# A change to a kernel

A Trainium2 kernel in Tile for eight cores. Each change is traced through the code before it is run; then its result is given, and at the end why.

## The inputs

From the reference program:

~~~python
kernel_name = 'mk_decoder_postln_d1_seqx_r8_ae8476'
~~~

The reference program's inputs, by name, type and shape, before any split over the cores:

~~~text
x: bfloat16 [16, 56, 128]
ctx_1024: bfloat16 [16, 1500, 128]
mask_1x1xSxS2_ff0: bfloat16 [1, 1, 56, 1500]
L0_attn_Wq: bfloat16 [128, 128]
L0_attn_bq: bfloat16 [128]
L0_attn_Wk: bfloat16 [128, 128]
L0_attn_bk: bfloat16 [128]
L0_attn_Wv: bfloat16 [128, 128]
L0_attn_bv: bfloat16 [128]
L0_attn_Wo: bfloat16 [128, 128]
L0_attn_bo: bfloat16 [128]
L0_attn_slopes: bfloat16 [16]
L0_xattn_Wq: bfloat16 [128, 128]
L0_xattn_bq: bfloat16 [128]
L0_xattn_Wk: bfloat16 [128, 128]
L0_xattn_bk: bfloat16 [128]
L0_xattn_Wv: bfloat16 [128, 128]
L0_xattn_bv: bfloat16 [128]
L0_xattn_Wo: bfloat16 [128, 128]
L0_xattn_bo: bfloat16 [128]
L0_ffn_shared_w1: bfloat16 [512, 128]
L0_ffn_shared_b1: bfloat16 [512]
L0_ffn_shared_w2: bfloat16 [128, 512]
L0_ffn_shared_b2: bfloat16 [128]
L0_ffn_router_w: bfloat16 [8, 128]
L0_ffn_router_b: bfloat16 [8]
L0_ffn_spec_w1: bfloat16 [8, 512, 128]
L0_ffn_spec_b1: bfloat16 [8, 512]
L0_ffn_spec_w2: bfloat16 [8, 128, 512]
L0_ffn_spec_b2: bfloat16 [8, 128]
~~~

## The kernel

This version passes the check below.

~~~python
import math
import ml_dtypes
import numpy as np
import concourse.bass as bass
import concourse.tile as tile
from concourse import mybir
BF = mybir.dt.bfloat16
F32 = mybir.dt.float32
AF = mybir.ActivationFunctionType
ALU = mybir.AluOpType
AX = mybir.AxisListType
NB = 2
Q = 56
TOK = NB * Q
D = 128
KT = 12
KP = 125
SK = 1500
NE = 8
FF = 512
REM = 12
EPS = 1e-5
GROUPS = [list(range(8))]
CORES = ("core_a", "core_b", "hbm")
def input_shard_spec():
    return {
        "x": (CORES, None, None),
        "ctx_1024": (CORES, None, None),
        "L0_ffn_spec_w1": (CORES, None, None),
        "L0_ffn_spec_w2": (CORES, None, None),
    }
def _tables():
    p = np.arange(128)
    own = ((p[:, None] % 64) // 8 == np.arange(8)[None, :]).astype(np.float32)
    kpos = np.zeros((128, 64), np.float32)
    lim = np.zeros((128, 2), np.float32)
    for base in (0, 64):
        kpos[base, :Q] = np.arange(Q) - (Q - 1)
        kpos[base + 1, :Q] = np.arange(Q)
        lim[base, 1] = 3e38
        lim[base + 1, 0] = -3e38
    m4 = ((p[:, None] % 32) // 8 == np.arange(4)[None, :]).astype(np.float32)
    eq = (p[:, None] % 64 == np.arange(Q)[None, :]).astype(np.float32)
    bt = np.concatenate([np.eye(128, dtype=np.float32), own, kpos, lim, m4, eq], axis=1)
    return bt.astype(ml_dtypes.bfloat16)
def kernel(tc, ins, outs):
    nc = tc.nc
    PE, DVE, ACT, POOL, SP = nc.tensor, nc.vector, nc.scalar, nc.gpsimd, nc.sync
    ins = {k: v[tuple(slice(None) for _ in v.shape)] for k, v in ins.items()}
    out = outs[0][:, :, :]
    bt_np = _tables()
    bt_d = nc.inline_tensor(bt_np, name="bt_tab")
    NBT = bt_np.shape[1]
    with (
        tc.sbuf_pool(name="cst", bufs=1) as cst,
        tc.sbuf_pool(name="wrk", bufs=1) as wrk,
        tc.sbuf_pool(name="prob", bufs=3) as prob,
        tc.manual_schedule(),
    ):
        psA_cm = tc.psum_pool(name="psA", bufs=1)
        psA = psA_cm.__enter__()
        def bank(slot, name, dtype=F32):
            return psA.tile([128, 512] if dtype == F32 else [128, 1024], dtype, name=name, tag=f"a{slot}", bufs=1)
        bt = cst.tile([128, NBT], BF, name="bt")
        x_sb = cst.tile([TOK, D], BF, name="x_sb")
        w1 = [cst.tile([128, D], BF, name=f"w1_{i}") for i in range(4)]
        w2 = [cst.tile([128, D], BF, name=f"w2_{i}") for i in range(4)]
        ctxT = [cst.tile([128, SK], BF, name=f"ctxT{b}") for b in range(NB)]
        ctxr = cst.tile([NB * REM, D], BF, name="ctxr")
        bcol = [cst.tile([128, 1], BF, name=f"bcol{i}") for i in range(6)]
        sl = cst.tile([128, 8], BF, name="sl")
        msk = cst.tile([Q, SK], BF, name="msk")
        mskt = cst.tile([128, 2 * KP], BF, name="mskt")
        rtw = cst.tile([NE, D], BF, name="rtw")
        shw1 = cst.tile([128, 4, D], BF, name="shw1")
        shw2 = cst.tile([128, FF], BF, name="shw2")
        spw1 = cst.tile([128, 4, D], BF, name="spw1")
        spw2 = cst.tile([128, FF], BF, name="spw2")
        zrow = cst.tile([128, 3, D], BF, name="zrow")
        b2m = cst.tile([128, D], BF, name="b2m")
        b1r = cst.tile([128, D], BF, name="b1r")
        ones = cst.tile([128, 32], BF, name="ones")
        one0 = cst.tile([128, TOK], BF, name="one0")
        epsc = cst.tile([128, 1], F32, name="epsc")
        mhalf = cst.tile([128, 1], F32, name="mhalf")
        xT = wrk.tile([128, NB, 64], BF, name="xT")
        v1 = wrk.tile([128, 16, NB, 9], BF, name="v1")
        combp = wrk.tile([128, 128], BF, name="combp")
        SP.dma_start(out=x_sb[:], in_=ins["x"].rearrange("b q d -> (b q) d"))
        ACT.dma_start(out=bt[:], in_=bt_d[:, :])
        SP.dma_start(out=w1[0][:], in_=ins["L0_attn_Wq"])
        ACT.dma_start(out=w1[1][:], in_=ins["L0_attn_Wk"])
        ACT.preload_act_table_set("natural_log_exp_and_others")
        SP.dma_start(out=w1[2][:], in_=ins["L0_attn_Wv"])
        SP.dma_start(out=w2[1][:], in_=ins["L0_xattn_Wk"])
        SP.dma_start_transpose(out=ctxT[0][:, :SK - REM], in_=ins["ctx_1024"][0, :SK - REM])
        ACT.dma_start(out=w1[3][:], in_=ins["L0_attn_Wo"])
        ACT.dma_start(out=w2[2][:], in_=ins["L0_xattn_Wv"])
        SP.dma_start(out=ctxr[:], in_=ins["ctx_1024"][:, SK - REM:])
        SP.dma_start(out=w2[0][:], in_=ins["L0_xattn_Wq"])
        SP.dma_start(out=msk[:], in_=ins["mask_1x1xSxS2_ff0"][0, 0])
        SP.dma_start_transpose(out=ctxT[1][:, :SK - REM], in_=ins["ctx_1024"][1, :SK - REM])
        SP.dma_start(out=spw1[:], in_=ins["L0_ffn_spec_w1"][0].rearrange("(c p) d -> p c d", c=4))
        SP.dma_start(out=spw2[:], in_=ins["L0_ffn_spec_w2"][0])
        SP.dma_start(out=shw1[:], in_=ins["L0_ffn_shared_w1"].rearrange("(c p) d -> p c d", c=4))
        SP.dma_start(out=shw2[:], in_=ins["L0_ffn_shared_w2"])
        SP.dma_start(out=w2[3][:], in_=ins["L0_xattn_Wo"])
        for r in range(2):
            SP.dma_start(out=mskt[64 * r:64 * r + Q], in_=ins["mask_1x1xSxS2_ff0"][0, 0, :, SK - 2 * KP:])
        def bias_col(i, n):
            POOL.dma_start(out=bcol[i][:], in_=ins[n].unsqueeze(1))
        for r in range(2):
            POOL.dma_start(out=sl[64 * r:64 * r + 64, :],
                           in_=ins["L0_attn_slopes"][8 * r:8 * r + 8].unsqueeze(0).to_broadcast([64, 8]))
        bias_col(0, "L0_attn_bq")
        bias_col(1, "L0_attn_bk")
        slr = cst.tile([128, 8, Q], BF, name="slr")
        lim = bt[:, 200:202]
        POOL.tensor_scalar(out=slr[:], in0=sl[:].unsqueeze(2).to_broadcast([128, 8, Q]), scalar1=lim[:, 0:1],
                           scalar2=lim[:, 1:2], op0=ALU.max, op1=ALU.min)
        bias_col(3, "L0_xattn_bk")
        bias_col(2, "L0_attn_bv")
        bias_col(4, "L0_xattn_bq")
        bias_col(5, "L0_xattn_bv")
        DVE.memset(xT[:], 0.0)
        DVE.memset(v1[:], 0.0)
        for b in range(NB):
            DVE.memset(v1[64 * b:64 * b + Q, :, b, 8:9], 1.0)
        DVE.memset(epsc[:], EPS)
        DVE.memset(one0[:], 0.0)
        DVE.memset(one0[0:1, :], 1.0)
        DVE.memset(zrow[:], 0.0)
        DVE.memset(b1r[:], 0.0)
        DVE.memset(b2m[:], 0.0)
        DVE.memset(combp[:], 0.0)
        DVE.memset(combp[:, 8:9], 1.0)
        DVE.memset(ones[:], 1.0)
        DVE.memset(mhalf[:], -0.5)
        for i, n in enumerate(["L0_attn_bo", "L0_xattn_bo"]):
            POOL.dma_start(out=zrow[0:1, i], in_=ins[n].unsqueeze(0))
        POOL.dma_start(out=b2m[0:8], in_=ins["L0_ffn_spec_b2"])
        POOL.dma_start(out=b2m[8:9], in_=ins["L0_ffn_shared_b2"].unsqueeze(0))
        POOL.dma_start(out=zrow[0:1, 2, :NE], in_=ins["L0_ffn_router_b"].unsqueeze(0))
        POOL.dma_start(out=rtw[:], in_=ins["L0_ffn_router_w"])
        POOL.dma_start(out=b1r[0:4], in_=ins["L0_ffn_shared_b1"].rearrange("(c p) -> c p", c=4))
        POOL.dma_start(out=b1r[4:36], in_=ins["L0_ffn_spec_b1"].rearrange("e (c p) -> (e c) p", c=4))
        o = 0
        ident = bt[:, o:o + 128]; o += 128
        own8 = bt[:, o:o + 8]; o += 8
        kpos = bt[:, o:o + 64]; o += 64
        lim = bt[:, o:o + 2]; o += 2
        m4 = bt[:, o:o + 4]; o += 4
        eq = bt[:, o:o + Q]; o += Q
        def ln_stats(r, name):
            st = wrk.tile([TOK, 6], F32, name=name + "_st")
            mv = wrk.tile([TOK, 2], F32, name=name + "_mv")
            DVE.bn_stats(out=st[:], in_=r)
            DVE.bn_aggr(out=mv[:], in_=st[:])
            return mv
        def rstd_act(mv, name):
            rs = wrk.tile([TOK, 1], F32, name=name + "_rs")
            lv = wrk.tile([TOK, 1], F32, name=name + "_lv")
            ACT.activation(out=lv[:], in_=mv[:, 1:2], func=AF.Ln, bias=epsc[:TOK, 0:1])
            ACT.activation(out=rs[:], in_=lv[:], func=AF.Exp, scale=-0.5)
            return rs
        def rstd_pool(mv, name):
            rs = wrk.tile([TOK, 1], F32, name=name + "_rs")
            ve = wrk.tile([TOK, 1], F32, name=name + "_ve")
            DVE.tensor_scalar(out=ve[:], in0=mv[:, 1:2], scalar1=EPS, scalar2=None, op0=ALU.add)
            POOL.tensor_tensor(out=rs[:], in0=ve[:], in1=mhalf[:TOK], op=ALU.pow)
            return rs
        def normalise(mv, rs, r, o):
            DVE.tensor_scalar(out=o, in0=r, scalar1=mv[:, 0:1], scalar2=rs[:, 0:1], op0=ALU.subtract, op1=ALU.mult)
        def w_T(slot, w, name, evict):
            pt = bank(slot, name + "_p", BF)
            PE.transpose(pt[:, :D], w[:], ident)
            t = cst.tile([128, D], BF, name=name)
            evict(t[:], pt[:, :D])
            return t[:]
        def by_dve(o, i):
            DVE.tensor_copy(out=o, in_=i)
        def by_act(o, i):
            ACT.activation(out=o, in_=i, func=AF.Copy)
        def q_scale(qps, bias, name):
            qs = wrk.tile([128, TOK], BF, name=name + "_s")
            DVE.tensor_scalar(out=qs[:], in0=qps, scalar1=bias, scalar2=1.0 / math.sqrt(8.0), op0=ALU.add, op1=ALU.mult)
            return qs
        def q_block(qs, b, name):
            t = wrk.tile([128, 8, Q], BF, name=f"{name}_{b}")
            DVE.tensor_tensor(out=t[:], in0=qs[:, Q * b:Q * b + Q].unsqueeze(1).to_broadcast([128, 8, Q]),
                              in1=own[:], op=ALU.mult)
            return t
        own = cst.tile([128, 8, Q], BF, name="own")
        k2 = [cst.tile([128, SK], BF, name=f"k2_{b}") for b in range(NB)]
        v2 = [cst.tile([KP, KT, D], BF, name=f"v2_{b}") for b in range(NB)]
        def keys(slot, b, h, evict):
            t = bank(slot, f"pk2_{b}{h}")
            PE.matmul(t[:, :500], wk2T, ctxT[b][:, 500 * h:500 * h + 500], start=True, stop=True)
            if evict == "act":
                ACT.activation(out=k2[b][:, 500 * h:500 * h + 500], in_=t[:, :500], func=AF.Identity, bias=bcol[3][:, 0:1])
            else:
                DVE.tensor_scalar(out=k2[b][:, 500 * h:500 * h + 500], in0=t[:, :500], scalar1=bcol[3][:, 0:1],
                                  scalar2=None, op0=ALU.add)
        def values_mm(b, h, t):
            for i in range(4):
                k = 4 * h + i
                PE.matmul(t[:KP, 128 * i:128 * i + 128], ctxT[b][:, KP * k:KP * k + KP], wv2T, start=True, stop=True)
        def values_out(b, h, t):
            DVE.tensor_copy(out=v2[b][:, 4 * h:4 * h + 4].rearrange("p t d -> p (t d)"), in_=t[:KP, :])
        px = bank(0, "px", BF)
        PE.transpose(px[:, :TOK], x_sb[:], ident[:TOK, :TOK])
        DVE.tensor_copy(out=xT[:, :, :Q], in_=px[:, :TOK].rearrange("p (b q) -> p b q", b=NB))
        wqT = w_T(1, w1[0], "wqT", by_dve)
        DVE.tensor_copy(out=own[:], in_=own8.unsqueeze(2).to_broadcast([128, 8, Q]))
        wkT = w_T(2, w1[1], "wkT", by_act)
        xTf = xT[:].rearrange("p b q -> p (b q)")
        pq = bank(4, "pq")
        PE.matmul(pq[:, :128], wqT, xTf, start=True, stop=True)
        pk = bank(5, "pk")
        PE.matmul(pk[:, :128], wkT, xTf, start=True, stop=True)
        kT = wrk.tile([128, NB, 64], BF, name="kT")
        qs1 = wrk.tile([128, NB, Q], BF, name="qs1")
        DVE.tensor_scalar(out=qs1[:], in0=pq[:, :128].rearrange("p (b q) -> p b q", b=NB)[:, :, :Q], scalar1=bcol[0][:, 0:1],
                          scalar2=1.0 / math.sqrt(8.0), op0=ALU.add, op1=ALU.mult)
        ACT.activation(out=kT[:].rearrange("p b q -> p (b q)"), in_=pk[:, :128], func=AF.Identity, bias=bcol[1][:, 0:1])
        qs1f = qs1[:].rearrange("p b q -> p (b q)")
        qb1 = [q_block(qs1f, b, "qb1") for b in range(NB)]
        wvT = w_T(3, w1[2], "wvT", by_act)
        s1 = [bank(6 + r, f"s1_{r}") for r in range(2)]
        def self_scores(b):
            for r in range(2):
                PE.matmul(s1[r][64 * b:64 * b + 64, :448], kT[64 * r:64 * r + 64, b],
                          qb1[b][64 * r:64 * r + 64].rearrange("p h q -> p (h q)"), start=True, stop=False)
        self_scores(0)
        pv = bank(0, "pv")
        PE.matmul(pv[:, :D], xTf, wvT, start=True, stop=True)
        self_scores(1)
        for r in range(2):
            for b in range(NB):
                PE.matmul(s1[r][64 * b:64 * b + 64, :448], kpos[64 * r:64 * r + 64, :],
                          slr[64 * r:64 * r + 64].rearrange("p h q -> p (h q)"), start=False, stop=True)
        for b in range(NB):
            DVE.tensor_copy(out=v1[64 * b:64 * b + Q, :, b, 0:8], in_=pv[64 * b:64 * b + Q, :D].rearrange("p (h d) -> p h d", d=8))
        p1 = wrk.tile([128, 2, 8, Q], BF, name="p1")
        for r in range(2):
            ACT.activation(out=p1[:, r].rearrange("p h q -> p (h q)"), in_=s1[r][:, :448], func=AF.Exp)
        wk2T = w_T(1, w2[1], "wk2T", by_dve)
        wv2T = w_T(4, w2[2], "wv2T", by_dve)
        woT = w_T(2, w1[3], "woT", by_dve)
        prx = bank(3, "prx", BF)
        PE.transpose(prx[:, :NB * REM], ctxr[:], ident[:NB * REM, :NB * REM])
        for b in range(NB):
            DVE.tensor_copy(out=ctxT[b][:, SK - REM:], in_=prx[:, REM * b:REM * b + REM])
        pn = bank(5, "pn")
        for r in range(2):
            for h in range(8):
                e = 8 * r + h
                PE.matmul(pn[:Q, 18 * e:18 * e + 18], p1[:, r, h], v1[:, e].rearrange("p b n -> p (b n)"), start=True, stop=True)
        pn4 = pn[:Q, :288].rearrange("p (h b n) -> p h b n", h=16, b=NB)
        rd1 = wrk.tile([Q, 16, NB], F32, name="rd1")
        DVE.reciprocal(out=rd1[:], in_=pn4[:, :, :, 8])
        on1 = wrk.tile([Q, NB, 16, 8], BF, name="on1")
        DVE.tensor_tensor(out=on1[:].rearrange("p b h d -> p h b d"), in0=pn4[:, :, :, 0:8],
                          in1=rd1[:].unsqueeze(3).to_broadcast([Q, 16, NB, 8]), op=ALU.mult)
        keys(6, 0, 0, "act")
        keys(7, 0, 1, "act")
        po1 = bank(0, "po1")
        PE.matmul(po1[:TOK, :D], one0[:], zrow[:, 0], start=True, stop=False)
        PE.matmul(po1[:TOK, :D], ident[:TOK, :TOK], x_sb[:], start=False, stop=False)
        pot = bank(2, "pot", BF)
        for b in range(NB):
            PE.transpose(pot[:, Q * b:Q * b + Q], on1[:, b].rearrange("p h d -> p (h d)"), ident[:Q, :Q])
        oT = wrk.tile([128, TOK], BF, name="oT")
        DVE.tensor_scalar(out=oT[:], in0=pot[:, :TOK], scalar1=bcol[2][:, 0:1], scalar2=None, op0=ALU.add)
        wq2T = w_T(1, w2[0], "wq2T", by_act)
        PE.matmul(po1[:TOK, :D], oT[:], woT, start=False, stop=True)
        r1 = po1[:TOK, :D]
        mv1 = ln_stats(r1, "ln1")
        rs1 = rstd_act(mv1, "ln1")
        keys(3, 0, 2, "act")
        pm = bank(4, "pm", BF)
        for t in range(KT):
            PE.transpose(pm[:KP, 64 * t:64 * t + Q], msk[:, KP * t:KP * t + KP], ident[:Q, :Q])
        em = cst.tile([KP, KT, Q], BF, name="em")
        ACT.activation(out=em[:], in_=pm[:KP, :768].rearrange("p (t q) -> p t q", t=KT)[:, :, :Q], func=AF.Exp)
        x1b = wrk.tile([TOK, D], BF, name="x1b")
        normalise(mv1, rs1, r1, x1b[:])
        px1 = bank(1, "px1", BF)
        PE.transpose(px1[:, :TOK], x1b[:], ident[:TOK, :TOK])
        x1T = wrk.tile([128, TOK], BF, name="x1T")
        DVE.tensor_copy(out=x1T[:], in_=px1[:, :TOK])
        tv = [bank(5 + h, f"pv2_{h}") for h in range(3)]
        values_mm(0, 0, tv[0])
        pq2 = bank(2, "pq2")
        PE.matmul(pq2[:, :TOK], wq2T, x1T[:], start=True, stop=True)
        qs2 = q_scale(pq2[:, :TOK], bcol[4][:, 0:1], "qb2")
        qb2 = [q_block(qs2, 0, "qb2")]
        keys(3, 1, 0, "act")
        values_mm(0, 1, tv[1])
        values_mm(0, 2, tv[2])
        x1 = wrk.tile([TOK, D], F32, name="x1")
        normalise(mv1, rs1, r1, x1[:])
        for h in range(3):
            values_out(0, h, tv[h])
        psA_cm.__exit__(None, None, None)
        psX_cm = tc.psum_pool(name="psX", bufs=1, reuse_waits="tile")
        psX = psX_cm.__enter__()
        un2 = wrk.tile([128, 4, NB, Q], BF, name="un2")
        NG = NB * 8
        probs, accs = {}, {}
        def scores(g):
            s2 = psX.tile([128, 3, 512], F32, name=f"s2_{g}", tag="sc", bufs=2)
            folded = g == NG - 1
            for k in range(3):
                u = 3 * g + k
                b, t, r = u // 24, (u % 24) // 2, u % 2
                if folded:
                    PE.matmul(s2[:KP, k, :448], mskc[64 * r:64 * r + Q, KP * (t - KT + 2):KP * (t - KT + 2) + KP],
                              eqr[64 * r:64 * r + Q].rearrange("p h q -> p (h q)"), start=True, stop=False)
                PE.matmul(s2[:KP, k, :448], k2[b][64 * r:64 * r + 64, KP * t:KP * t + KP],
                          qb2[b][64 * r:64 * r + 64].rearrange("p h q -> p (h q)"), start=not folded, stop=True)
            p2 = prob.tile([KP, 3, 448], BF, name="p2", bufs=6)
            ACT.activation(out=p2[:], in_=s2[:KP, :, :448], func=AF.Exp)
            if folded:
                probs[g] = p2
                return
            p3 = prob.tile([KP, 3, 448], BF, name="p3", bufs=7)
            k = 0
            while k < 3:
                u = 3 * g + k
                t = (u % 24) // 2
                n = 2 if (u % 2 == 0 and k < 2) else 1
                DVE.tensor_tensor(out=p3[:, k:k + n].rearrange("p r (h q) -> p (r h) q", q=Q),
                                  in0=p2[:, k:k + n].rearrange("p r (h q) -> p (r h) q", q=Q),
                                  in1=em[:, t].unsqueeze(1).to_broadcast([KP, 8 * n, Q]), op=ALU.mult)
                k += n
            probs[g] = p3
        def pv_tile(b, t):
            if t == 0:
                accs[b] = psX.tile([128, 512], F32, name=f"a2_{b}", tag="sm", bufs=2)
            acc = accs[b]
            us = [24 * b + 2 * t + r for r in range(2)]
            ps = [probs[u // 3][:, u % 3] for u in us]
            for i in range(2):
                for g in range(4):
                    cs = slice((g % 2) * 224, (g % 2) * 224 + 224)
                    lhs = v2[b][:, t, 32 * g:32 * g + 32] if i == 0 else ones[:KP, :32]
                    PE.matmul(acc[32 * g:32 * g + 32, 224 * i:224 * i + 224], lhs, ps[g // 2][:, cs],
                              start=(t == 0 and i == 0), stop=(t == KT - 1), skip_group_check=True)
        own_w = cst.tile([128, 2 * FF], BF, name="own_w")
        sh_w = cst.tile([128, 2 * FF], BF, name="sh_w")
        all_w = cst.tile([128, NE, 2 * FF], BF, name="all_w")
        ally = wrk.tile([TOK, 8, D], BF, name="ally")
        DVE.tensor_copy(out=all_w[0:1, 0, 0:1], in_=ctxT[0][0:1, 0:1])
        DVE.tensor_copy(out=all_w[0:1, 0, 0:1], in_=ctxT[1][0:1, 0:1])
        cc_cm = tc.collective(replica_groups=GROUPS, shared_outs=[all_w[:], ally[:]], sems=2)
        cc = cc_cm.__enter__()
        recv_w, recv_y = cc.sems
        late = {}
        def spare(name, dtype=F32):
            return psX.tile([128, 512] if dtype == F32 else [128, 1024], dtype, name=name, tag="sm", bufs=2)
        def expert_T(a, c2, dst, nm):
            pt = spare("pt_" + nm, BF)
            for c in range(4):
                PE.transpose(pt[:, 128 * c:128 * c + 128], a[:, c], ident)
                PE.transpose(pt[:, FF + 128 * c:FF + 128 * c + 128], c2[:, 128 * c:128 * c + 128], ident)
            DVE.tensor_copy(out=dst[:], in_=pt[:])
        def late_values(b, h):
            t = spare(f"pvl_{b}{h}")
            values_mm(b, h, t)
            values_out(b, h, t)
        def late_keys(b, h):
            t = spare(f"pkl_{b}{h}")
            PE.matmul(t[:, :500], wk2T, ctxT[b][:, 500 * h:500 * h + 500], start=True, stop=True)
            DVE.tensor_scalar(out=k2[b][:, 500 * h:500 * h + 500], in0=t[:, :500], scalar1=bcol[3][:, 0:1],
                              scalar2=None, op0=ALU.add)
        def small_weights():
            pt = spare("pt_w", BF)
            PE.transpose(pt[:, :NE], rtw[:], ident[:NE, :NE])
            PE.transpose(pt[:, 128:256], w2[3][:], ident)
            late["w"] = t = cst.tile([128, 256], BF, name="rt_wo2")
            DVE.tensor_copy(out=t[:, :NE], in_=pt[:, :NE])
            DVE.tensor_copy(out=t[:, 128:], in_=pt[:, 128:256])
            m4f = cst.tile([128, 4], F32, name="m4f")
            DVE.tensor_copy(out=m4f[:], in_=m4)
            late["wm"] = w2m = cst.tile([128, 4, D], BF, name="w2m")
            for j in range(4):
                POOL.tensor_scalar(out=w2m[:, j], in0=t[:, 128:], scalar1=m4f[:, j:j + 1], scalar2=1.0,
                                   op0=ALU.mult, op1=ALU.mult)
        bv2 = cst.tile([128, TOK], BF, name="bv2")
        POOL.tensor_copy(out=bv2[:], in_=bcol[5][:].to_broadcast([128, TOK]))
        eqr = cst.tile([128, 8, Q], BF, name="eqr")
        POOL.tensor_copy(out=eqr[:], in_=eq.unsqueeze(1).to_broadcast([128, 8, Q]))
        band = cst.tile([128, 36, TOK], BF, name="band")
        mskc = cst.tile([128, 2 * KP], BF, name="mskc")
        def after(g):
            if g == 0:
                late_keys(1, 1)
            elif g == 1:
                expert_T(spw1, spw2, own_w, "sp")
                late["inc_w"] = cc.remote_dma_broadcast_einops(all_w[:], own_w[:], remote_sem=recv_w,
                                                               repeat="R p f -> S p R f")
                for e in range(9):
                    POOL.tensor_copy(out=band[:, 4 * e:4 * e + 4],
                                     in_=ident[:, 4 * e:4 * e + 4].unsqueeze(2).to_broadcast([128, 4, TOK]))
            elif g == 2:
                qb2.append(q_block(qs2, 1, "qb2"))
                late_keys(1, 2)
            elif g in (3, 4, 5):
                late_values(1, g - 3)
            elif g == 6:
                small_weights()
            elif g == 7:
                expert_T(shw1, shw2, sh_w, "sh")
            elif g == 12:
                for r in range(2):
                    DVE.tensor_scalar(out=mskc[64 * r:64 * r + Q], in0=mskt[64 * r:64 * r + Q], scalar1=-3e38,
                                      scalar2=None, op0=ALU.max)
        rd2 = [wrk.tile([128, 224], F32, name=f"rd2_{b}") for b in range(NB)]
        def scale_rows(b):
            DVE.tensor_tensor(out=un2[:, :, b], in0=accs[b][:, 0:224].rearrange("p (j q) -> p j q", j=4),
                              in1=rd2[b][:].rearrange("p (j q) -> p j q", j=4), op=ALU.mult)
        scores(0)
        scores(1)
        for g in range(NG):
            if g + 2 < NG:
                scores(g + 2)
            after(g)
            if g >= 2:
                lo = 3 * (g - 2) // 2
                for u in range(lo, 3 * (g - 1) // 2):
                    pv_tile(u // KT, u % KT)
            if 9 <= g < 13:
                c = g - 9
                DVE.reciprocal(out=rd2[0][:, 56 * c:56 * c + 56], in_=accs[0][:, 224 + 56 * c:224 + 56 * c + 56])
                if g == 12:
                    scale_rows(0)
        for u in range(3 * (NG - 2) // 2, 3 * NG // 2):
            pv_tile(u // KT, u % KT)
        ld2 = wrk.tile([128, 224], F32, name="ld2")
        ACT.activation(out=ld2[:], in_=accs[1][:, 224:448], func=AF.Ln)
        ACT.activation(out=rd2[1][:], in_=ld2[:], func=AF.Exp, scale=-1.0)
        scale_rows(1)
        wo2T, rtT, w2m = late["w"][:, 128:], late["w"][:, :NE], late["wm"]
        inc_w = late["inc_w"]
        po2 = psX.tile([128, 512], F32, name="po2", tag="sm", bufs=2)
        PE.matmul(po2[:TOK, :D], one0[:], zrow[:, 1], start=True, stop=False)
        PE.matmul(po2[:TOK, :D], bv2[:], wo2T, start=False, stop=False)
        for j in range(4):
            PE.matmul(po2[:TOK, :D], un2[:, j].rearrange("p b q -> p (b q)"), w2m[:, j], start=False, stop=(j == 3))
        r2 = wrk.tile([TOK, D], F32, name="r2")
        DVE.tensor_tensor(out=r2[:], in0=po2[:TOK, :D], in1=x1[:], op=ALU.add)
        mv2 = ln_stats(r2[:], "ln2")
        rs2 = rstd_act(mv2, "ln2")
        ACT.preload_act_table(AF.Gelu_apprx_tanh)
        psX_cm.__exit__(None, None, None)
        psF_cm = tc.psum_pool(name="psF", bufs=1, reuse_waits="tile")
        psF = psF_cm.__enter__()
        def small(name, dtype=F32):
            return psF.tile([128, 512] if dtype == F32 else [128, 1024], dtype, name=name, tag="sm", bufs=2)
        groups = [[0], [1, 2], [3, 4], [5, 6], [7], [8]]
        hp = {}
        def h_bias(k):
            hp[k] = psF.tile([128, 2, 512], F32, name=f"ph{k}", tag="h", bufs=3)
            for i, e in enumerate(groups[k]):
                PE.matmul(hp[k][:, i, :448], b1r[:], band[:, 4 * e:4 * e + 4].rearrange("p c t -> p (c t)"),
                          start=True, stop=False, skip_group_check=True)
        def weights(e):
            return sh_w[:] if e == 0 else all_w[:, e - 1]
        def expert_h(k):
            n = len(groups[k])
            for i, e in enumerate(groups[k]):
                for c in range(4):
                    PE.matmul(hp[k][:, i, TOK * c:TOK * c + TOK], weights(e)[:, 128 * c:128 * c + 128], x2T[:, 0],
                              start=False, stop=(c == 3), skip_group_check=True)
            hg = wrk.tile([128, 2, 4, TOK], BF, name="hg", bufs=4)
            ACT.activation(out=hg[:, :n].rearrange("p n c t -> p n (c t)"), in_=hp[k][:, :n, :448], func=AF.Gelu_apprx_tanh)
            return hg
        def expert_y(k, hg):
            py = small(f"py{k}")
            for i, e in enumerate(groups[k]):
                ys = py[:TOK, D * i:D * i + D]
                for c in range(4):
                    PE.matmul(ys, hg[:, i, c], weights(e)[:, FF + 128 * c:FF + 128 * c + 128],
                              start=(c == 0), stop=(c == 3 and e > 0))
                if e == 0:
                    PE.matmul(ys, combT[:], b2m[:], start=False, stop=True)
            for i, e in enumerate(groups[k]):
                ys = py[:TOK, D * i:D * i + D]
                if e == 0:
                    DVE.tensor_tensor(out=accm[:], in0=ys, in1=x2[:], op=ALU.add)
                else:
                    DVE.scalar_tensor_tensor(out=accm[:], in0=ys, scalar=comb[:, e - 1:e], in1=accm[:],
                                             op0=ALU.mult, op1=ALU.add)
        for k in range(3):
            h_bias(k)
        x2b = wrk.tile([TOK, D], BF, name="x2b")
        normalise(mv2, rs2, r2[:], x2b[:])
        px2 = small("px2", BF)
        PE.transpose(px2[:, :TOK], x2b[:], ident[:TOK, :TOK])
        x2T = wrk.tile([128, 2, TOK], BF, name="x2T")
        DVE.tensor_copy(out=x2T[:, 0], in_=px2[:, :TOK])
        x2 = wrk.tile([TOK, D], F32, name="x2")
        normalise(mv2, rs2, r2[:], x2[:])
        x2l = wrk.tile([TOK, D], BF, name="x2l")
        DVE.tensor_tensor(out=x2l[:], in0=x2[:], in1=x2b[:], op=ALU.subtract)
        hgs = {0: expert_h(0)}
        cc.wait_inc(recv_w, inc_w, acquire=[all_w[:]])
        px3 = small("px3", BF)
        PE.transpose(px3[:, :TOK], x2l[:], ident[:TOK, :TOK])
        DVE.tensor_copy(out=x2T[:, 1], in_=px3[:, :TOK])
        hgs[1] = expert_h(1)
        plg = small("plg")
        PE.matmul(plg[:TOK, :NE], one0[:], zrow[:, 2, :NE], start=True, stop=False)
        for i in range(2):
            PE.matmul(plg[:TOK, :NE], x2T[:, i], rtT, start=False, stop=(i == 1))
        lg = wrk.tile([TOK, NE], F32, name="lg")
        DVE.tensor_copy(out=lg[:], in_=plg[:TOK, :NE])
        top = wrk.tile([TOK, 8], F32, name="top")
        DVE.max(out=top[:], in_=lg[:])
        hm = wrk.tile([TOK, 1], F32, name="hm")
        DVE.tensor_scalar(out=hm[:], in0=top[:, 0:1], scalar1=top[:, 1:2], scalar2=-0.5, op0=ALU.add, op1=ALU.mult)
        th = wrk.tile([TOK, NE], F32, name="th")
        ACT.activation(out=th[:], in_=lg[:], func=AF.Tanh, bias=hm[:, 0:1])
        DVE.memset(top[:, 2:8], 3e38)
        rep = wrk.tile([TOK, NE], F32, name="rep")
        DVE.match_replace(out=rep[:], in_to_replace=top[:], in_values=lg[:], imm_value=3e38)
        selm = wrk.tile([TOK, NE], F32, name="selm")
        DVE.tensor_scalar(out=selm[:], in0=rep[:], scalar1=3e38, scalar2=0.5, op0=ALU.is_equal, op1=ALU.mult)
        comb = wrk.tile([TOK, NE], F32, name="comb")
        DVE.scalar_tensor_tensor(out=comb[:], in0=th[:], scalar=1.0, in1=selm[:], op0=ALU.add, op1=ALU.mult)
        DVE.tensor_copy(out=combp[:TOK, 0:NE], in_=comb[:])
        hgs[2] = expert_h(2)
        h_bias(3)
        pct = small("pct", BF)
        PE.transpose(pct[:, :TOK], combp[:TOK], ident[:TOK, :TOK])
        combT = wrk.tile([128, TOK], BF, name="combT")
        DVE.tensor_copy(out=combT[:], in_=pct[:, :TOK])
        accm = wrk.tile([TOK, D], F32, name="accm")
        hgs[3] = expert_h(3)
        expert_y(0, hgs[0])
        expert_y(1, hgs[1])
        h_bias(4)
        hgs[4] = expert_h(4)
        expert_y(2, hgs[2])
        h_bias(5)
        hgs[5] = expert_h(5)
        for k in range(3, 6):
            expert_y(k, hgs[k])
        mv3 = ln_stats(accm[:], "ln3")
        rs3 = rstd_pool(mv3, "ln3")
        yb = wrk.tile([TOK, D], BF, name="yb")
        normalise(mv3, rs3, accm[:], yb[:])
        inc_y = cc.remote_dma_broadcast_einops(ally[:], yb[:], remote_sem=recv_y, repeat="R p f -> S p R f")
        cc.wait_inc(recv_y, inc_y, acquire=[ally[:]])
        cc_cm.__exit__(None, None, None)
        SP.dma_start(out=out.rearrange("b q d -> (b q) d").rearrange("(r t) d -> t r d", r=8), in_=ally[:])
        psF_cm.__exit__(None, None, None)
~~~

## The check

Each version is built for the chip and then run in the instruction-level simulator with its race detector on. The run must end, and the outputs must be finite and agree with the reference within bounds. A version can fail by a data race, a semaphore race, a deadlock, NaN or inf, wrong values, a read of memory that it has not written, or a refusal by the build. The simulator fills memory that was never written with NaN and refuses most reads of bytes that still belong to an earlier tile. Tile gives a tile its slot at its first write; tiles of one tag take their slots in the order in which the code first writes them, while other ready work may be reordered; a deadlock over slots is found when the kernel is built.

## Change 1, to the kernel above

~~~diff
--- before.py
+++ after.py
@@ -86,6 +86,7 @@
         xT = wrk.tile([128, NB, 64], BF, name="xT")
         v1 = wrk.tile([128, 16, NB, 9], BF, name="v1")
         combp = wrk.tile([128, 128], BF, name="combp")
+        warmer = cst.tile([128, 512], BF, name="warmer")
         SP.dma_start(out=x_sb[:], in_=ins["x"].rearrange("b q d -> (b q) d"))
         ACT.dma_start(out=bt[:], in_=bt_d[:, :])
         SP.dma_start(out=w1[0][:], in_=ins["L0_attn_Wq"])
@@ -99,9 +100,9 @@
         SP.dma_start(out=ctxr[:], in_=ins["ctx_1024"][:, SK - REM:])
         SP.dma_start(out=w2[0][:], in_=ins["L0_xattn_Wq"])
         SP.dma_start(out=msk[:], in_=ins["mask_1x1xSxS2_ff0"][0, 0])
-        SP.dma_start_transpose(out=ctxT[1][:, :SK - REM], in_=ins["ctx_1024"][1, :SK - REM])
         SP.dma_start(out=spw1[:], in_=ins["L0_ffn_spec_w1"][0].rearrange("(c p) d -> p c d", c=4))
         SP.dma_start(out=spw2[:], in_=ins["L0_ffn_spec_w2"][0])
+        SP.dma_start_transpose(out=ctxT[1][:, :SK - REM], in_=ins["ctx_1024"][1, :SK - REM])
         SP.dma_start(out=shw1[:], in_=ins["L0_ffn_shared_w1"].rearrange("(c p) d -> p c d", c=4))
         SP.dma_start(out=shw2[:], in_=ins["L0_ffn_shared_w2"])
         SP.dma_start(out=w2[3][:], in_=ins["L0_xattn_Wo"])
@@ -114,12 +115,14 @@
                            in_=ins["L0_attn_slopes"][8 * r:8 * r + 8].unsqueeze(0).to_broadcast([64, 8]))
         bias_col(0, "L0_attn_bq")
         bias_col(1, "L0_attn_bk")
+        bias_col(2, "L0_attn_bv")
+        bias_col(3, "L0_xattn_bk")
+        DVE.memset(zrow[:], 0.0)
+        POOL.dma_start(out=zrow[0:1, 0], in_=ins["L0_attn_bo"].unsqueeze(0))
         slr = cst.tile([128, 8, Q], BF, name="slr")
         lim = bt[:, 200:202]
         POOL.tensor_scalar(out=slr[:], in0=sl[:].unsqueeze(2).to_broadcast([128, 8, Q]), scalar1=lim[:, 0:1],
                            scalar2=lim[:, 1:2], op0=ALU.max, op1=ALU.min)
-        bias_col(3, "L0_xattn_bk")
-        bias_col(2, "L0_attn_bv")
         bias_col(4, "L0_xattn_bq")
         bias_col(5, "L0_xattn_bv")
         DVE.memset(xT[:], 0.0)
@@ -129,15 +132,14 @@
         DVE.memset(epsc[:], EPS)
         DVE.memset(one0[:], 0.0)
         DVE.memset(one0[0:1, :], 1.0)
-        DVE.memset(zrow[:], 0.0)
         DVE.memset(b1r[:], 0.0)
         DVE.memset(b2m[:], 0.0)
         DVE.memset(combp[:], 0.0)
         DVE.memset(combp[:, 8:9], 1.0)
         DVE.memset(ones[:], 1.0)
         DVE.memset(mhalf[:], -0.5)
-        for i, n in enumerate(["L0_attn_bo", "L0_xattn_bo"]):
-            POOL.dma_start(out=zrow[0:1, i], in_=ins[n].unsqueeze(0))
+        DVE.memset(warmer[:], 0.0)
+        POOL.dma_start(out=zrow[0:1, 1], in_=ins["L0_xattn_bo"].unsqueeze(0))
         POOL.dma_start(out=b2m[0:8], in_=ins["L0_ffn_spec_b2"])
         POOL.dma_start(out=b2m[8:9], in_=ins["L0_ffn_shared_b2"].unsqueeze(0))
         POOL.dma_start(out=zrow[0:1, 2, :NE], in_=ins["L0_ffn_router_b"].unsqueeze(0))
@@ -190,6 +192,10 @@
             DVE.tensor_tensor(out=t[:], in0=qs[:, Q * b:Q * b + Q].unsqueeze(1).to_broadcast([128, 8, Q]),
                               in1=own[:], op=ALU.mult)
             return t
+        scratch = bank(3, "scratch")
+        def warm(n, w=128):
+            for _ in range(n):
+                PE.matmul(scratch[:, :w], ident, warmer[:, :w], start=True, stop=True)
         own = cst.tile([128, 8, Q], BF, name="own")
         k2 = [cst.tile([128, SK], BF, name=f"k2_{b}") for b in range(NB)]
         v2 = [cst.tile([KP, KT, D], BF, name=f"v2_{b}") for b in range(NB)]
@@ -245,7 +251,6 @@
         for r in range(2):
             ACT.activation(out=p1[:, r].rearrange("p h q -> p (h q)"), in_=s1[r][:, :448], func=AF.Exp)
         wk2T = w_T(1, w2[1], "wk2T", by_dve)
-        wv2T = w_T(4, w2[2], "wv2T", by_dve)
         woT = w_T(2, w1[3], "woT", by_dve)
         prx = bank(3, "prx", BF)
         PE.transpose(prx[:, :NB * REM], ctxr[:], ident[:NB * REM, :NB * REM])
@@ -264,6 +269,7 @@
                           in1=rd1[:].unsqueeze(3).to_broadcast([Q, 16, NB, 8]), op=ALU.mult)
         keys(6, 0, 0, "act")
         keys(7, 0, 1, "act")
+        warm(1)
         po1 = bank(0, "po1")
         PE.matmul(po1[:TOK, :D], one0[:], zrow[:, 0], start=True, stop=False)
         PE.matmul(po1[:TOK, :D], ident[:TOK, :TOK], x_sb[:], start=False, stop=False)
@@ -272,32 +278,34 @@
             PE.transpose(pot[:, Q * b:Q * b + Q], on1[:, b].rearrange("p h d -> p (h d)"), ident[:Q, :Q])
         oT = wrk.tile([128, TOK], BF, name="oT")
         DVE.tensor_scalar(out=oT[:], in0=pot[:, :TOK], scalar1=bcol[2][:, 0:1], scalar2=None, op0=ALU.add)
-        wq2T = w_T(1, w2[0], "wq2T", by_act)
+        keys(3, 0, 2, "act")
         PE.matmul(po1[:TOK, :D], oT[:], woT, start=False, stop=True)
         r1 = po1[:TOK, :D]
         mv1 = ln_stats(r1, "ln1")
         rs1 = rstd_act(mv1, "ln1")
-        keys(3, 0, 2, "act")
-        pm = bank(4, "pm", BF)
-        for t in range(KT):
-            PE.transpose(pm[:KP, 64 * t:64 * t + Q], msk[:, KP * t:KP * t + KP], ident[:Q, :Q])
-        em = cst.tile([KP, KT, Q], BF, name="em")
-        ACT.activation(out=em[:], in_=pm[:KP, :768].rearrange("p (t q) -> p t q", t=KT)[:, :, :Q], func=AF.Exp)
+        wv2T = w_T(4, w2[2], "wv2T", by_act)
+        wq2T = w_T(1, w2[0], "wq2T", by_dve)
+        tv = [bank(5 + h, f"pv2_{h}") for h in range(3)]
+        values_mm(0, 0, tv[0])
+        warm(4)
+        values_mm(0, 1, tv[1])
         x1b = wrk.tile([TOK, D], BF, name="x1b")
         normalise(mv1, rs1, r1, x1b[:])
         px1 = bank(1, "px1", BF)
         PE.transpose(px1[:, :TOK], x1b[:], ident[:TOK, :TOK])
         x1T = wrk.tile([128, TOK], BF, name="x1T")
         DVE.tensor_copy(out=x1T[:], in_=px1[:, :TOK])
-        tv = [bank(5 + h, f"pv2_{h}") for h in range(3)]
-        values_mm(0, 0, tv[0])
+        values_mm(0, 2, tv[2])
         pq2 = bank(2, "pq2")
         PE.matmul(pq2[:, :TOK], wq2T, x1T[:], start=True, stop=True)
         qs2 = q_scale(pq2[:, :TOK], bcol[4][:, 0:1], "qb2")
         qb2 = [q_block(qs2, 0, "qb2")]
         keys(3, 1, 0, "act")
-        values_mm(0, 1, tv[1])
-        values_mm(0, 2, tv[2])
+        pm = bank(4, "pm", BF)
+        for t in range(KT):
+            PE.transpose(pm[:KP, 64 * t:64 * t + Q], msk[:, KP * t:KP * t + KP], ident[:Q, :Q])
+        em = cst.tile([KP, KT, Q], BF, name="em")
+        ACT.activation(out=em[:], in_=pm[:KP, :768].rearrange("p (t q) -> p t q", t=KT)[:, :, :Q], func=AF.Exp)
         x1 = wrk.tile([TOK, D], F32, name="x1")
         normalise(mv1, rs1, r1, x1[:])
         for h in range(3):
~~~

### Trace

1. The diff, hunk by hunk.
   - Adds `warmer`, `[128, 512]` BF, in `cst` (1 KiB per partition).
   - Moves the transpose into `ctxT[1]` on the SP queue behind `spw1` and `spw2`.
   - Moves `bias_col(2)` and `bias_col(3)` ahead of the `slr` operation. Moves the `zrow` memset and the first `zrow` DMA there too.
   - Splits the `zrow` bias loop into two single DMAs and adds a memset of `warmer`.
   - Adds `scratch = bank(3, "scratch")` (tag `a3`, one slot) and `warm(n, w)`, which issues PE matmuls into it.
   - Removes the early `wv2T` (bank 4).
   - Adds `warm(1)` after `keys(7, 0, 1)`.
   - Moves `keys(3, 0, 2)` ahead of the closing `po1` matmul. `wv2T` (now `by_act`) and `wq2T` (now `by_dve`) follow `rs1`. The `tv` tiles, two `values_mm` and `warm(4)` come earlier; `pm` and `em` come later.

2. `warmer`: does anything write it before PE reads it? `DVE.memset(warmer[:], 0.0)` covers all 512 columns, and it stands in the code before every `warm` call. Each matmul reads `warmer[:, :128]` and `ident`, both BF and both on 128 partitions. The output `scratch[:, :128]` is F32, 512 bytes inside one 2 KiB bank. The operands are legal, and 1 KiB of SBUF is small growth.

3. `zrow`: does the memset still precede the DMAs? `DVE.memset(zrow[:], 0.0)` now stands directly before `POOL.dma_start(out=zrow[0:1, 0], ...)`. The write to row slot 1 and the router bias in slot 2 come later. The overlapping memset and DMA are a tracked dependency, so the bias survives. `po1` reads `zrow[:, 0]` after that. All six `bias_col` calls are still present, each once: 0, 1, 2, 3, 4, 5.

4. The moved transpose: could two transposing streams overlap? Both `dma_start_transpose` calls are issued from SP. The Trainium skill's DMA page defines a stream as the transposes issued from one engine, so there is still one stream. `ctxT[1][:, :SK - REM]` is first read by `keys(3, 1, 0, "act")`, far later and with a dependency. The tail columns come from `prx` and are disjoint.

5. `wv2T`: is the name bound before its first use? Inside `values_mm` it is read at call time. `wv2T = w_T(4, w2[2], "wv2T", by_act)` precedes `values_mm(0, 0, tv[0])`. `wq2T` precedes `pq2`. `late_values` runs much later.

6. Tags other than `a3`, in first-write order.
   - `a4`: `pq`, `wv2T_p`, `pm`. `pq` is last read by `qs1`, and `wv2T_p` by its ACT copy, both before the next writer.
   - `a5`: `pk`, `pn`, `pv2_0`. `pn` is last read by `on1`, before `values_mm(0, 0, ...)`.
   - `a6` and `a7`: the `s1` tiles, then `pk2_00` and `pk2_01`, then `pv2_1` and `pv2_2`. Each is evicted by ACT before its successor.
   - `a1`: `wqT_p`, `wk2T_p`, `wq2T_p`, `px1`. The `wq2T` copy precedes `px1`.
   - `a2`: `wkT_p`, `woT_p`, `pot`, `pq2`. The `oT` read precedes `pq2`.
   - `a0` is unchanged: `po1` keeps the slot until `normalise` into `x1`.
   
   In each of these, every access to the old tile is in the code before the first write of the next.

7. Tag `a3`, the single slot of `bufs=1`. `scratch` is declared early, but its slot comes at its first write. The first writes on `a3` in code order are:
   - `wvT_p`, evicted by ACT;
   - `prx`, evicted by the two DVE copies into `ctxT`;
   - `scratch`, at `warm(1)`;
   - `pk2_02`, at `keys(3, 0, 2, "act")`;
   - `pk2_10`, at `keys(3, 1, 0, "act")`.
   
   The early declaration therefore does not block `wvT_p` or `prx`.

8. When is `scratch` released, so that `pk2_02` may have the slot? A tile's release depends on all its accessors. They are the one matmul of `warm(1)` and the four of `warm(4)`. The PE instructions run in the code as:
   - `warm(1)` writes `scratch`;
   - the two opening `po1` matmuls and the `pot` transposes;
   - `PE.matmul(t[:, :500], wk2T, ...)` for `pk2_02`;
   - the closing `po1` matmul;
   - the transposes for `wv2T` and `wq2T`;
   - `values_mm(0, 0, tv[0])`;
   - `warm(4)` writes `scratch` again.
   
   So the matmul of `pk2_02` needs the only `a3` slot, which `scratch` holds until `warm(4)` is done. `warm(4)` stands behind that same matmul on the same engine.

9. Could `warm(4)` be taken first and so free the slot? By data it depends only on `warmer`, `ident` and `warm(1)`, so a free scheduler might hoist it. The kernel, however, is inside `tc.manual_schedule()`, whose name says that the written order is kept. The Trainium skill's TensorE page also says matmuls start and complete in program order; only weight loads are pulled ahead. Once issued as written, PE cannot pass the waiting matmul. The inner working of `manual_schedule` is not printed, which is the remaining doubt.

10. Could the second `warm` simply write a bank now owned by `pk2_02`, giving a stale access instead? That would need `scratch` to be released after `warm(1)`. The release covers all accessors, the later four included, so the cycle is met before any stale write.

11. Remaining places. `pk2_10` comes after `warm(4)` and `pk2_02`, so it adds no cycle of its own. `em` is written before `scores(0)`. `tv` is evicted by `values_out` before `psA` closes. `k2[0]` columns 1000 to 1499 come from `pk2_02`, which is the blocked tile.

12. Weighing. The operands, moved loads and other tags hold. The one fault is on `a3`: `pk2_02` waits for the release of `scratch`, and that release waits for the four matmuls of `warm(4)`, queued behind `pk2_02` on PE. With the written order this is certain on every run and would be found when the kernel is built. The forecast is a deadlock over the slot; a pass remains possible only if the scheduler hoists `warm(4)`.

Verdict before the run: it deadlocks (chance of passing: 10 in 100).

### Result

The version deadlocked.

~~~text
concourse.bass_interp.DeadlockException: Deadlock detected!
Tile pk2_02_299 (needed by I-300, InstMatmult from kernel.py::204) is waiting for a slot of tag 'a3' of pool 'psA' (bufs=1); all of that tag's slots are held by scratch_200.
If the tiles on a line above must be live at the same time, raise bufs= for their tag or give some of them another tag.
Core 0, ins I-301, InstActivation from kernel.py::206 deadlocked waiting for instruction I-300, InstMatmult from kernel.py::204 to complete in instruction I-301
Core 0, ins I-302, InstMatmult from kernel.py::282 deadlocked waiting for instruction I-300, InstMatmult from kernel.py::204 to start in instruction I-302
Core 0, ins I-305, InstBNStats from kernel.py::159 deadlocked waiting for instruction I-302, InstMatmult from kernel.py::282 to complete in instruction I-305
Core 0, ins I-306, InstBNStatsAggregate from kernel.py::160 deadlocked waiting for instruction I-305, InstBNStats from kernel.py::159 to complete in instruction I-306
Core 0, ins I-309, InstActivation from kernel.py::165 deadlocked waiting for instruction I-306, InstBNStatsAggregate from kernel.py::160 to complete in instruction I-309
Core 0, ins I-309, InstActivation from kernel.py::165 deadlocked waiting for instruction I-301, InstActivation from kernel.py::206 to start in instruction I-309
Core 0, ins I-310, InstActivation from kernel.py::166 deadlocked waiting for instruction I-309, InstActivation from kernel.py::165 to complete in instruction I-310
Core 0, ins I-312, InstMatmult from kernel.py::178 deadlocked waiting for instruction I-302, InstMatmult from kernel.py::282 to start in instruction I-312
Core 0, ins I-314, InstActivation from kernel.py::185 deadlocked waiting for instruction I-312, InstMatmult from kernel.py::178 to complete in instruction I-314
Core 0, ins I-314, InstActivation from kernel.py::185 deadlocked waiting for instruction I-310, In
~~~

## Trying a fix

Step 8 found this: pk2_02_299, needed by matmul I-300, waits for the one a3 slot, held by scratch_200 until `warm(4)`, which PE reaches after I-300. The message is cut after I-314. A repair must give each `warm` call its own tile; no other tile of a one-slot tag straddles a successor.

~~~diff
--- before.py
+++ after.py
@@ -193,6 +193,6 @@
                               in1=own[:], op=ALU.mult)
             return t
-        scratch = bank(3, "scratch")
         def warm(n, w=128):
+            scratch = bank(3, "scratch")
             for _ in range(n):
                 PE.matmul(scratch[:, :w], ident, warmer[:, :w], start=True, stop=True)
~~~

On `a3` the order becomes `prx`, first `scratch`, `pk2_02`, second `scratch`, `pk2_10`, each finished before the next first write. `warm(4)` now also waits for the ACT eviction of `pk2_02`, which stands earlier and needs nothing from it. PSUM does not grow. What remains is a second fault hidden behind the deadlock, among the moved loads or evictions, or an objection to tiles that nobody reads; both seem unlikely. Chance of passing: 92 in 100.

The patched version passed the check.

The pass confirms that a tile per `warm` call breaks the cycle, and that nothing hidden behind it fails the check. The patch cures the fault and keeps all of the change. The "must" before the run was too strong. By the printed order one `scratch` on tag `a6` or `a7` would also break the cycle: `pk2_00` and `pk2_01` are evicted before `warm(1)` in the code, and `pv2_1` and `pv2_2` are first written after `warm(4)`. That was not run. No moved hunk was tested alone, and the patched version was not run on a chip.

## Why change 1 failed

The deciding rule is that a tile gets its slot at its first write and gives it back only after all its accessors. With `bufs=1`, an engine that keeps the written order must not first write another tile of the tag between two of its own uses of the old one. The slot rule comes from the statement of the check, the release from the description of Tile.

Before the change each tile of `a3` had its last use in the code before the next tile's first write.

On a chip. The build stops while the instructions are being ordered, so no program exists and nothing reaches a chip.

The trace in hindsight. Step 8 decided it. The stalled PE order in the message settles the doubt of step 9, where the order rested on the name of `tc.manual_schedule()`, and the slot still being held bears out step 10.

One count in step 1 is false: "two `values_mm`" come earlier. All three do, because `values_mm(0, 2, tv[2])` now stands before `pq2`, where it used to follow `keys(3, 1, 0, "act")`. The same line counts `warm(4)` among what comes earlier, but the diff adds it. Nothing later depends on either.

To carry over. When one tile is used at several places, as by a helper that is called several times, list every first write of its tag between its first and last use: with `bufs=1` and a kept engine order, any other tile that the same engine first writes there waits for a release queued behind it.
